# A change to a kernel

A Trainium2 kernel in Tile. Each change is traced through the code before it is run; then its result is given, and at the end why.

## The inputs

The reference program's inputs, by name, type and shape:

~~~text
L0_attn_hidden_states: float32 [1, 2048, 128]
L0_attn_Wi: float32 [128, 128]
L0_attn_Wg: float32 [128, 128]
L0_attn_Wo: float32 [128, 128]
L0_attn_A_diag: float32 [128]
L0_attn_B_param: float32 [128, 128, 2]
L0_attn_C_param: float32 [128, 128, 2]
L0_attn_D: float32 [128]
L0_attn_dt: float32 [128]
L0_attn_norm_weight: float32 [128]
L0_ffn_Wg: float32 [128, 128]
L0_ffn_bg: float32 [128]
L0_ffn_We: float32 [8, 128, 128]
L0_ffn_be: float32 [8, 128]
L1_attn_W_qkv: float32 [128, 384]
L1_attn_b_qkv: float32 [384]
L1_attn_W_o: float32 [128, 128]
L1_attn_b_o: float32 [128]
L1_ffn_Wqkv: float32 [6, 128, 3072]
L1_ffn_q_scale: float32 [6, 64]
L1_ffn_k_scale: float32 [6, 64]
L1_ffn_Wo: float32 [6, 1024, 128]
L1_ffn_ln_g: float32 [6, 128]
L1_ffn_ln_b: float32 [6, 128]
L1_ffn_W1: float32 [6, 128, 682]
L1_ffn_b1: float32 [6, 682]
L1_ffn_W2: float32 [6, 341, 128]
L1_ffn_b2: float32 [6, 128]
~~~

## The kernel

This version passes the check below. Parts that the changes do not touch are left out, as marked.

~~~python
import math
from contextlib import ExitStack
import numpy as np
import concourse.bass as bass
import concourse.tile as tile
from concourse import mybir
from concourse.masks import make_identity
F32 = mybir.dt.float32
BF16 = mybir.dt.bfloat16
I32 = mybir.dt.int32
AF = mybir.ActivationFunctionType
ALU = mybir.AluOpType
AX = mybir.AxisListType
PSUM = bass.MemoryType.PSUM
P = 128
T = 2048
NT = T // P
G = 4
NG = NT // G
GW = G * P
EPS = 1e-5
NEG = -1e30
EXPERTS = 8
HEADS1 = 16
HD1 = P // HEADS1
NGRP = 4
DEPTH = 6
HEADS = 16
HD = 64
INNER = HEADS * HD
NPAIR = HEADS // 2
WIN = 32
# ... lines 33 to 36 left out
CL = 16
NCH = T // CL
PAD = NCH // 2
def _bc(ap, shape):
    return ap.unsqueeze(len(shape) - 1).to_broadcast(shape)
class InOrder:
    def __init__(self, tc, engine):
        self._tc, self._engine = tc, engine
    def __getattr__(self, name):
        call = getattr(self._engine, name)
        def run(*args, **kw):
            return self._tc.keep_in_program_order(call(*args, **kw))
        return run
class Kernel:
    def __init__(self, tc, args):
        self.tc = tc
        self.nc = tc.nc
        self.a = args
    def constants(self, pool):
        nc = self.nc
        self.ident = pool.tile([P, P], F32, name="ident")
        make_identity(nc, self.ident)
        self.ident16 = pool.tile([P, P], BF16, name="ident16")
        nc.vector.tensor_copy(self.ident16, self.ident)
        self.mhalf = pool.tile([P, HEADS], F32, name="mhalf")
        nc.gpsimd.memset(self.mhalf, -0.5)
        self.ones_row = pool.tile([1, P], F32, name="ones_row")
        nc.vector.memset(self.ones_row, 1.0)
    def rsqrt(self, pool, y, x, shape, tag):
        nc = self.nc
        half = pool.tile(shape, I32, name=f"{tag}_half", tag=f"{tag}_half")
        nc.vector.tensor_single_scalar(half, x.bitcast(I32), 1, op=ALU.logical_shift_right)
        nc.vector.tensor_scalar(y.bitcast(I32), half, -1.0, float(0x5F3759DF), ALU.mult, ALU.add)
        for _ in range(3):
            t = pool.tile(shape, F32, name=f"{tag}_nt", tag=f"{tag}_nt")
# ... lines 72 to 78 stand in the diff
            st = pool.tile([P, 6], F32, name="ln_st")
            nc.vector.bn_stats(st, x[:, g * G + j, :])
            nc.vector.bn_aggr(mv[:, j, :], st)
        var = pool.tile([P, G], F32, name="ln_var")
# ... lines 83 to 89 stand in the diff
                h, x[:, g * G + j, :], mv[:, j, 0:1], r[:, j : j + 1], ALU.subtract, ALU.mult
            )
            nc.tensor.transpose(pt[:, j * P : (j + 1) * P], h, self.ident)
        nc.scalar.copy(hT, pt)
    def stage1(self, x):
        nc, tc, a = self.nc, self.tc, self.a
        with ExitStack() as ctx:
            w = ctx.enter_context(tc.tile_pool(name="s1w", bufs=1))
            keep = ctx.enter_context(tc.tile_pool(name="s1keep", bufs=1))
            pool = ctx.enter_context(tc.tile_pool(name="s1", bufs=3))
            psum = ctx.enter_context(tc.tile_pool(name="s1p", bufs=8, space=PSUM))
            w4 = w.tile([P, 3, P], F32, name="w_igo")
            nc.scalar.dma_start(w4, a["w0"])
            wi, wg, wo = w4[:, 0, :], w4[:, 1, :], w4[:, 2, :]
            bt = w.tile([P, 2, P], F32, name="bt")
            nc.scalar.dma_start(bt, a["bt"])
            ct = w.tile([P, 2, P], F32, name="ct")
            nc.scalar.dma_start(ct, a["ct"])
            vec = w.tile([P, 4], F32, name="vec0")
            nc.scalar.dma_start(vec, a["vec0"])
            nc.vector.tensor_scalar_mul(ct[:, 1, :], ct[:, 1, :], -1.0)
            diag_d = w.tile([P, P], F32, name="diag_d")
            nc.vector.tensor_scalar_mul(diag_d, self.ident, vec[:, 2:3])
            nc.vector.tensor_scalar_mul(wo, wo, vec[:, 3:4])
            npow = int(math.log2(T // 2)) + 1
            am = w.tile([P, 1], F32, name="am")
            nc.vector.tensor_scalar_max(am, vec[:, 0:1], 0.0)
# ... lines 117 to 119 left out
            nc.vector.tensor_tensor(dta, dt, am, ALU.mult)
            den = w.tile([P, 1], F32, name="den")
            nc.vector.tensor_scalar(den, dta, dt, 1.0, ALU.mult, ALU.add)
            pw = w.tile([P, npow, 4], F32, name="pw")
            nc.vector.reciprocal(pw[:, 0, 0:1], den)
            nc.vector.tensor_copy(pw[:, 0, 3:4], pw[:, 0, 0:1])
            nc.vector.tensor_scalar(pw[:, 0, 1:2], dta, pw[:, 0, 0:1], -1.0, ALU.mult, ALU.mult)
            nc.vector.tensor_scalar_mul(pw[:, 0, 2:3], dt, pw[:, 0, 0:1])
            for k in range(npow - 1):
                tr = w.tile([P, 1], F32, name=f"tr{k}")
                nc.vector.tensor_tensor(tr, pw[:, k, 0:1], pw[:, k, 3:4], ALU.add)
                off = w.tile([P, 1], F32, name=f"off{k}")
                nc.vector.tensor_tensor(off, pw[:, k, 1:2], pw[:, k, 2:3], ALU.mult)
                for i in (0, 3):
                    nc.vector.scalar_tensor_tensor(
                        pw[:, k + 1, i : i + 1], pw[:, k, i : i + 1], pw[:, k, i : i + 1], off,
                        ALU.mult, ALU.add,
# ... lines 137 to 142 left out
            while n < CL:
                for c in range(2):
                    t = w.tile([P, n], F32, name=f"rt{k}{c}")
                    nc.vector.tensor_scalar_mul(t, rows[:, 1, 0:n], pw[:, k, 2 + c : 3 + c])
                    nc.vector.scalar_tensor_tensor(
                        rows[:, c, n : 2 * n], rows[:, 0, 0:n], pw[:, k, c : c + 1], t,
                        ALU.mult, ALU.add,
# ... lines 150 to 152 left out
            xsT = keep.tile([P, T], F32, name="xsT")
            gate = keep.tile([P, NT, P], F32, name="gate")
            f1 = keep.tile([P, CL, 2, NCH], F32, name="f1")
            ys = keep.tile([P, CL, 2, NCH], F32, name="ys")
            yo = keep.tile([P, 2, NCH, CL], F32, name="yo")
            cpg = GW // CL
            for g in range(NG):
                hT = pool.tile([P, GW], F32, name="hT")
                self.norm_transposed(pool, psum, x, g, hT)
                px = psum.tile([P, GW], F32, name="px", tag="b")
                nc.tensor.matmul(px, lhsT=wi, rhs=hT, start=True, stop=True)
                xs_g = xsT[:, g * GW : (g + 1) * GW]
                nc.scalar.copy(xs_g, px)
                for c in range(2):
                    pb = psum.tile([P, GW], F32, name="pb", tag="b")
# ... lines 168 to 173 left out
                pg = psum.tile([P, G, P], F32, name="pg", tag="b")
                for j in range(G):
                    nc.tensor.matmul(
                        pg[:, j, :], lhsT=hT[:, j * P : (j + 1) * P], rhs=wg, start=True, stop=True
# ... lines 178 to 180 left out
                nc.vector.tensor_tensor(gate[:, g * G : (g + 1) * G, :], pg, sg, ALU.mult)
            zp = [keep.tile([P, 2, PAD + NCH], F32, name=f"zp{i}") for i in range(2)]
            yp = [keep.tile([P, 2, PAD + NCH], F32, name=f"yp{i}") for i in range(2)]
# ... lines 184 to 187 left out
            for l in range(1, CL):
                t = pool.tile([P, 2, NCH], F32, name="zt")
                nc.vector.scalar_tensor_tensor(t, ys[:, l - 1], m12, f1[:, l], ALU.mult, ALU.add)
                zn = pool.tile([P, 2, NCH], F32, name="zn") if l < CL - 1 else zp[0][:, :, PAD:]
                nc.vector.scalar_tensor_tensor(zn, z, s_, t, ALU.mult, ALU.add)
                nc.vector.scalar_tensor_tensor(ys[:, l], zn, dt, ys[:, l - 1], ALU.mult, ALU.add)
                z = zn
            nc.vector.tensor_copy(yp[0][:, :, PAD:], ys[:, CL - 1])
            cur, step, k = 0, 1, int(math.log2(CL))
            while step < NCH:
                zc, yc, zn, yn = zp[cur], yp[cur], zp[1 - cur], yp[1 - cur]
                lo, hi = PAD - step, PAD + NCH - step
                for row, (old, new) in enumerate(((zc, zn), (yc, yn))):
                    t = pool.tile([P, 2, NCH], F32, name="dt_")
                    nc.vector.scalar_tensor_tensor(
                        t, zc[:, :, lo:hi], pw[:, k, 2 * row : 2 * row + 1], old[:, :, PAD:],
                        ALU.mult, ALU.add,
                    )
                    nc.vector.scalar_tensor_tensor(
                        new[:, :, PAD:], yc[:, :, lo:hi], pw[:, k, 2 * row + 1 : 2 * row + 2], t,
                        ALU.mult, ALU.add,
                    )
                cur, step, k = 1 - cur, 2 * step, k + 1
            cz = zp[cur][:, :, PAD - 1 : PAD - 1 + NCH]
            cy = yp[cur][:, :, PAD - 1 : PAD - 1 + NCH]
            for l in range(CL):
                t = pool.tile([P, 2, NCH], F32, name="ct_")
                nc.vector.scalar_tensor_tensor(
                    t, cz, rows[:, 0, l : l + 1], ys[:, l], ALU.mult, ALU.add
                )
                nc.vector.scalar_tensor_tensor(
                    yo[:, :, :, l], cy, rows[:, 1, l : l + 1], t, ALU.mult, ALU.add
                )
            yf = yo.rearrange("p c k l -> p c (k l)")
            for g in range(NG):
                po = psum.tile([P, G, P], F32, name="po", tag="b")
                for j in range(G):
                    cols = bass.ts(g * G + j, P)
                    nc.tensor.matmul(po[:, j, :], lhsT=yf[:, 0, cols], rhs=ct[:, 0, :], start=True, stop=False)
                    nc.tensor.matmul(po[:, j, :], lhsT=yf[:, 1, cols], rhs=ct[:, 1, :], start=False, stop=False)
                    nc.tensor.matmul(po[:, j, :], lhsT=xsT[:, cols], rhs=diag_d, start=False, stop=True)
                sq = pool.tile([P, G, P], F32, name="osq")
                nc.scalar.activation(sq, po, AF.Square)
                ss = pool.tile([P, G], F32, name="oss")
                nc.vector.reduce_sum(ss, sq, axis=AX.X)
                nc.vector.tensor_scalar(ss, ss, 1.0 / P, EPS, ALU.mult, ALU.add)
# ... lines 234 to 236 left out
                nc.vector.tensor_tensor(u, po, gate[:, g * G : (g + 1) * G, :], ALU.mult)
                pu = psum.tile([P, GW], F32, name="pu", tag="b")
                for j in range(G):
                    nc.tensor.transpose(pu[:, j * P : (j + 1) * P], u[:, j, :], self.ident)
                uT = pool.tile([P, GW], F32, name="uT")
                nc.scalar.copy(uT, pu)
                pr = psum.tile([P, G, P], F32, name="pr", tag="b")
                for j in range(G):
                    nc.tensor.matmul(
                        pr[:, j, :], lhsT=uT[:, j * P : (j + 1) * P], rhs=wo, start=True, stop=True
                    )
                for j in range(G):
                    xt = x[:, g * G + j, :]
                    nc.vector.scalar_tensor_tensor(xt, pr[:, j, :], r[:, j : j + 1], xt, ALU.mult, ALU.add)
# ... lines 251 to 261 left out
    def stage2(self, x):
        nc, tc, a = self.nc, self.tc, self.a
        with ExitStack() as ctx:
            w = ctx.enter_context(tc.tile_pool(name="s2w", bufs=1))
            pool = ctx.enter_context(tc.tile_pool(name="s2", bufs=2))
            psum = ctx.enter_context(tc.tile_pool(name="s2p", bufs=4, space=PSUM))
            psum_e = ctx.enter_context(tc.tile_pool(name="s2e", bufs=2, space=PSUM))
            wg, bg, we, be = self.w2
            base = 1024
            iota = w.tile([P, P], F32, name="iota")
            nc.gpsimd.iota(iota, pattern=[[1, P]], base=-base, channel_multiplier=0, allow_small_or_imprecise_dtypes=True)
            iota_e = w.tile([P, EXPERTS], F32, name="iota_e")
            nc.gpsimd.iota(iota_e, pattern=[[1, EXPERTS]], base=0, channel_multiplier=0, allow_small_or_imprecise_dtypes=True)
            iota_b = iota.unsqueeze(1).to_broadcast([P, G, P])
            iota_eb = iota_e.unsqueeze(1).to_broadcast([P, G, EXPERTS])
            wef = we.rearrange("p e f -> p (e f)")
            for g in range(NG):
                hT = pool.tile([P, GW], F32, name="hT1")
                self.norm_transposed(pool, psum, x, g, hT)
                pl = psum.tile([P, G, P], F32, name="pl", tag="b")
                for j in range(G):
                    nc.tensor.matmul(pl[:, j, :], lhsT=hT[:, j * P : (j + 1) * P], rhs=wg, start=True, stop=False)
                    nc.tensor.matmul(pl[:, j, :], lhsT=self.ones_row, rhs=bg, start=False, stop=True)
                mx = pool.tile([P, G], F32, name="mx")
                nc.vector.reduce_max(mx, pl, axis=AX.X)
                lx = pool.tile([P, G, P], F32, name="lx")
                nc.vector.tensor_tensor(lx, pl, _bc(mx, [P, G, P]), ALU.subtract)
                ex = pool.tile([P, G, P], F32, name="ex")
                nc.scalar.activation(ex, lx, AF.Exp)
                prob = pool.tile([P, G], F32, name="prob")
                nc.vector.reduce_sum(prob, ex, axis=AX.X)
                nc.vector.reciprocal(prob, prob)
                nc.vector.scalar_tensor_tensor(lx, lx, 0.0, iota_b, ALU.is_ge, ALU.mult)
                idx = pool.tile([P, G], F32, name="idx")
                nc.vector.tensor_reduce(idx, lx, axis=AX.X, op=ALU.min)
                idi = pool.tile([P, G], I32, name="idi")
                nc.vector.tensor_scalar_add(idi, idx, float(base))
# ... lines 299 to 301 left out
                nc.vector.tensor_tensor(wt, iota_eb, _bc(idx, [P, G, EXPERTS]), ALU.is_equal)
                nc.vector.tensor_tensor(wt, wt, _bc(prob, [P, G, EXPERTS]), ALU.mult)
                for j in range(G):
                    pe = psum_e.tile([P, EXPERTS, P], F32, name="pe")
                    pef = pe.rearrange("p e f -> p (e f)")
                    for h in range(2):
                        cols = bass.ts(h, 512)
                        nc.tensor.matmul(pef[:, cols], lhsT=hT[:, j * P : (j + 1) * P], rhs=wef[:, cols], start=True, stop=False)
                        nc.tensor.matmul(pef[:, cols], lhsT=self.ones_row, rhs=be[:, cols], start=False, stop=True)
                    sel = pool.tile([P, EXPERTS, P], F32, name="sel")
                    nc.vector.scalar_tensor_tensor(
                        sel, pe, 0.0, _bc(wt[:, j, :], [P, EXPERTS, P]), ALU.max, ALU.mult
                    )
                    ye = pool.tile([P, P], F32, name="ye")
                    nc.vector.reduce_sum(ye, sel.rearrange("p e f -> p f e"), axis=AX.X)
                    xt = x[:, g * G + j, :]
                    nc.gpsimd.tensor_tensor(xt, xt, ye, ALU.add)
    def load3(self, w):
        nc, a = self.nc, self.a
        wqk = w.tile([P, 2, NGRP, P], F32, name="wqk")
        nc.sync.dma_start(wqk, a["wqk1"])
        bqk = w.tile([P, 2, NGRP], F32, name="bqk")
        nc.sync.dma_start(bqk, a["bqk1"])
        wv = w.tile([P, P], F32, name="wv1")
        nc.sync.dma_start(wv, a["L1_attn_W_qkv"][:, 2 * P : 3 * P])
        bv = w.tile([1, P], F32, name="bv1")
        nc.sync.dma_start(bv, a["bv1"])
        wo = w.tile([P, P], F32, name="wo1")
        nc.sync.dma_start(wo, a["L1_attn_W_o"])
        bo = w.tile([P, 1], F32, name="bo1")
        nc.sync.dma_start(bo, a["bo1"])
        self.w3 = wqk, bqk, wv, bv, wo, bo
    def stage3(self, x, xT):
        nc, tc, a = self.nc, self.tc, self.a
        scale = HD1 ** -0.5
        with ExitStack() as ctx:
            w = ctx.enter_context(tc.tile_pool(name="s3w", bufs=1))
            keep = ctx.enter_context(tc.tile_pool(name="s3keep", bufs=1))
# ... lines 340 to 370 stand in the diff
                nc.vector.tensor_copy(
# ... lines 372 to 505 stand in the diff
        for i in range(3):
            cols = slice(i * INNER, (i + 1) * INNER)
            nc.sync.dma_start(wqkv[:, cols], a["L1_ffn_Wqkv"][l, :, cols])
        wo = w.tile([P, NPAIR, P], F32, name="wo4")
        nc.sync.dma_start(wo, a["L1_ffn_Wo"][l].rearrange("(a p) c -> p a c", p=P))
        w1 = w.tile([P, 2 * FFI], F32, name="w1")
        nc.sync.dma_start(w1, a["L1_ffn_W1"][l])
        w2 = w.tile([P, 3, P], F32, name="w2")
        for i, (c0, cn) in enumerate(FCH):
            nc.sync.dma_start(w2[0:cn, i, :], a["L1_ffn_W2"][l, c0 : c0 + cn, :])
        qks = w.tile([P, 4, HD], F32, name="qks")
        nc.sync.dma_start(qks, a["qks"][l].partition_broadcast(P))
        self.w4[l] = wqkv, wo, w1, w2, qks
    def stage4(self, x3T, out):
        nc, tc, a = self.nc, self.tc, self.a
        with ExitStack() as ctx:
            const = ctx.enter_context(tc.tile_pool(name="s4c", bufs=1))
            pool = ctx.enter_context(tc.tile_pool(name="s4", bufs=2))
            pool3 = ctx.enter_context(tc.tile_pool(name="s43", bufs=3))
            wk = ctx.enter_context(tc.tile_pool(name="s4wk", bufs=12))
            psum = ctx.enter_context(tc.tile_pool(name="s4b", bufs=4, space=PSUM))
            rot = const.tile([P, NT, 4, 32], F32, name="rot")
            nc.sync.dma_start(rot, a["rot"])
            carry = const.tile([P, 1], F32, name="carry")
            nc.sync.dma_start(carry, a["carry"])
            vec = const.tile([P, DEPTH, 9], F32, name="vec4")
            nc.sync.dma_start(vec, a["vec4"])
            mask = const.tile([P, 2 * WIN], BF16, name="mask4")
            mask0 = const.tile([P, 2 * WIN], BF16, name="mask40")
            nc.gpsimd.memset(mask, 0.0)
            for i in range(NWIN):
                m = mask[i * WIN : (i + 1) * WIN, :]
                nc.gpsimd.affine_select(
                    m, m, pattern=[[1, 2 * WIN]], compare_op=ALU.is_ge, fill=NEG, base=0, channel_multiplier=-1
                )
                nc.gpsimd.affine_select(
                    m, m, pattern=[[-1, 2 * WIN]], compare_op=ALU.is_ge, fill=NEG, base=WIN, channel_multiplier=1
                )
            nc.gpsimd.tensor_copy(mask0, mask)
            nc.gpsimd.memset(mask0[0:WIN, 0:WIN], NEG)
            mean_w = const.tile([P, P], F32, name="mean_w")
            nc.vector.memset(mean_w, 1.0 / P)
            s4 = [const.tile([P, T + 1], F32, name=f"s4_{i}") for i in range(2)]
# ... lines 549 to 553 left out
            for g in range(NG):
                cols = slice(g * GW, (g + 1) * GW)
                xc = pool.tile([P, GW], F32, name="xc")
                pr = self.norm_columns(xc, x3T[:, cols], mean_w, pool, psum)
                for h in range(2):
                    rs = slice(64 * h, 64 * h + 64)
                    nc.vector.tensor_tensor(
                        s4[0][rs, g * GW + h : (g + 1) * GW + h], xc[rs], pr[rs], ALU.mult
                    )
            pe, dve, act, gps, sp = (InOrder(tc, e) for e in (nc.tensor, nc.vector, nc.scalar, nc.gpsimd, nc.sync))
            st = [{} for _ in range(DEPTH * NT + 1)]
            ff = [{} for _ in range(DEPTH * NG)]
            def big(name):
                return psum.tile([P, 2, 512], F32, name=name, tag="big")
            def table(t):
                l, i = divmod(t, NT)
# ... lines 570 to 575 left out
                gps.tensor_tensor(
                    tab.rearrange("p n (h d) -> p n h d", h=2),
                    rot[:, i].unsqueeze(2).to_broadcast([P, 4, 2, 32]),
                    qks.rearrange("p n (h d) -> p n h d", h=2),
                    ALU.mult,
# ... lines 581 to 583 left out
            def project(t, s):
                l, i = divmod(t, NT)
# ... lines 586 to 595 left out
            def rotate(t, s):
                s_ = st[t]
                ps, tab = s_.pop(("ps", s)), s_["tab"]
                rq = pool.tile([P, INNER], F32, name=f"rot_a{s}")
                dve.tensor_tensor(
                    rq.rearrange("p (h d) -> p h d", d=HD),
                    ps.rearrange("p a (h d) -> p (a h) d", d=HD),
                    tab[:, 2 * s, :].unsqueeze(1).to_broadcast([P, HEADS, HD]),
                    ALU.mult,
                )
                rb = wk.tile([P, INNER], F32, name="rot_b", tag="wk")
                dve.tensor_tensor(
                    rb.rearrange("p (h e d) -> p h e d", e=2, d=32),
                    ps.rearrange("p a (h e d) -> p (a h) e d", e=2, d=32)[:, :, ::-1, :],
                    tab[:, 2 * s + 1, :].rearrange("p (e d) -> p e d", e=2).unsqueeze(1).to_broadcast([P, HEADS, 2, 32]),
                    ALU.mult,
                )
                s_["rq", s], s_["rb", s] = rq, rb
            def rotate_sum(t, s):
                rq = st[t]["rq", s]
                gps.tensor_tensor(rq, rq, st[t].pop(("rb", s)), ALU.add)
            def squares(t, s):
                sq = st[t].pop(("sq", s))
                dve.reduce_sum(st[t]["ss"][:, s, :], sq.rearrange("p (h d) -> p h d", d=HD), axis=AX.X)
            def norms(t):
                s_ = st[t]
                ss = s_.pop("ss")
                gps.tensor_scalar_max(ss, ss, 1e-24)
                rn = pool3.tile([P, 2, HEADS], F32, name="rn")
                gps.tensor_tensor(rn, ss, self.mhalf.unsqueeze(1).to_broadcast([P, 2, HEADS]), ALU.pow)
                s_["rn"] = rn
            def normed(t):
                v = st[t]["rq", 1].rearrange("p (h d) -> p h d", d=HD)
                gps.tensor_tensor(v, v, _bc(st[t]["rn"][:, 1, :], [P, HEADS, HD]), ALU.mult)
            def project_v(t):
                l, i = divmod(t, NT)
                wv = self.w4[l][0][:, 2 * INNER :].rearrange("p (a h d) -> p a h d", h=2, d=HD)
                pv = big("pv4")
                for h in range(2):
                    pe.matmul(pv[:, h, :], lhsT=s4[0][:, i * P : (i + 1) * P], rhs=wv[:, :, h, :], start=True, stop=True)
                vt, old = vts[t % 2], vts[1 - t % 2]
                vw = pool.tile([P, NWIN, NPAIR, HD + 1], F32, name="vw")
                for h in range(2):
                    if i:
                        sp.dma_start(vw[64 * h : 64 * h + 32, 0], old[P - WIN :, h])
                    else:
                        gps.memset(vw[64 * h : 64 * h + 32, 0], 0.0)
                act.copy(
                    vt.rearrange("p h n d -> p (h n) d")[:, :, 0:HD], pv.rearrange("p h (n d) -> p (h n) d", d=HD)
                )
                for w in range(NWIN):
                    for h in range(2):
                        for e in range(2):
                            if w + 1 - e < NWIN:
                                rs = slice(64 * h + 32 * e, 64 * h + 32 * e + 32)
                                sp.dma_start(vw[rs, w + 1 - e], vt[w * WIN : (w + 1) * WIN, h])
                st[t]["vw"] = vw
            def turn(t):
                i, s_ = t % NT, st[t]
                qT = wk.tile([P, NPAIR, P], F32, name="qT", tag="wk")
                kT = s_.pop("kT", None)
                if kT is None:
                    kT = pool3.tile([P, NPAIR, WIN + P], F32, name="kT")
                    gps.memset(kT[:, :, 0:WIN], 0.0)
                for s in range(2):
                    rq = s_.pop(("rq", s))
                    pt = big("pt")
                    pn = pt.rearrange("p a (n c) -> p (a n) c", c=P)
                    for n in range(NPAIR):
                        pe.transpose(pn[:, n, :], rq[:, n * P : (n + 1) * P], self.ident)
                    act.copy(qT if s == 0 else kT[:, :, WIN:], pn)
                s_["qT"], s_["kT"] = qT, kT
            def pass_on(t):
                if t % NT + 1 < NT:
                    kn = pool3.tile([P, NPAIR, WIN + P], F32, name="kT")
                    gps.tensor_scalar_mul(kn[:, :, 0:WIN], st[t]["kT"][:, :, P:], carry)
                    st[t + 1]["kT"] = kn
            def scores(t):
                s_ = st[t]
                qT, kT = s_.pop("qT"), s_.pop("kT")
                sc = big("sc4").rearrange("p h (n k) -> p h n k", k=2 * WIN)
                mk = mask0 if t % NT == 0 else mask
                for h in range(2):
                    pe.matmul(
                        sc[:, h], lhsT=self.ident16, rhs=mk.unsqueeze(1).to_broadcast([P, NPAIR, 2 * WIN]),
                        start=True, stop=False,
                    )
                for n in range(NPAIR):
                    for k in range(NWIN):
                        for h in range(2):
                            pe.matmul(
                                sc[k * WIN : (k + 1) * WIN, h, n, :],
                                lhsT=qT[64 * h : 64 * h + 64, n, k * WIN : (k + 1) * WIN],
                                rhs=kT[64 * h : 64 * h + 64, n, k * WIN : (k + 2) * WIN],
# ... lines 690 to 692 left out
                s_["sc"] = sc
            def shift(t):
                s_ = st[t]
                sc = s_.pop("sc").rearrange("p h n k -> p (h n) k")
                mx = pool.tile([P, HEADS], F32, name="mx4")
                dve.reduce_max(mx, sc, axis=AX.X)
                sm = wk.tile([P, HEADS, 2 * WIN], F32, name="sm", tag="wk")
                dve.tensor_tensor(sm, sc, _bc(mx, [P, HEADS, 2 * WIN]), ALU.subtract)
                gps.tensor_tensor(
                    sm.rearrange("p (h n) k -> p h n k", h=2),
                    sm.rearrange("p (h n) k -> p h n k", h=2),
                    _bc(s_.pop("rn")[:, 0, :].rearrange("p (n h) -> p h n", h=2), [P, 2, NPAIR, 2 * WIN]),
                    ALU.mult,
                )
                s_["sm"] = sm
            def expo(t):
                s_ = st[t]
                sm = s_.pop("sm")
                ex = wk.tile([P, NPAIR, 2, 2 * WIN], F32, name="ex4", tag="wk")
                act.activation(
                    ex.rearrange("p n h k -> p h n k"), sm.rearrange("p (h n) k -> p h n k", h=2), AF.Exp
                )
                s_["ex"] = ex
            def flip(t):
                ex = st[t].pop("ex")
                pt = big("ptp").rearrange("p a (n c) -> p (a n) c", c=P)
                for n in range(NPAIR):
                    pe.transpose(pt[:, n, :], ex[:, n].rearrange("p h k -> p (h k)"), self.ident)
                pT = wk.tile([P, NPAIR, P], F32, name="pT", tag="wk")
                act.copy(pT, pt)
                st[t]["pT"] = pT
            def weigh(t):
                pT, vw = st[t].pop("pT"), st[t].pop("vw")
                o = wk.tile([P, NPAIR, 2, HD], F32, name="o4", tag="wk")
                pos = []
                for f in range(2):
                    po = big("po4").rearrange("p h (n d) -> p h n d", d=P)
                    for n4 in range(4):
                        n = 4 * f + n4
                        for k in range(NWIN):
                            for h in range(2):
                                rs = slice(64 * h, 64 * h + 64)
                                pe.matmul(
                                    po[k * WIN : (k + 1) * WIN, h, n4, 0 : HD + 1],
                                    lhsT=pT[rs, n, k * WIN : (k + 1) * WIN],
                                    rhs=vw[rs, k, n, :],
                                    start=True,
                                    stop=True,
                                )
                    pos.append(po)
                for f, po in enumerate(pos):
                    rd = pool.tile([P, 2, 4], F32, name="rd4")
                    dve.reciprocal(rd, po[:, :, :, HD])
                    dve.tensor_tensor(
                        o[:, 4 * f : 4 * f + 4].rearrange("p n h d -> p h n d"),
                        po[:, :, :, 0:HD],
                        _bc(rd, [P, 2, 4, HD]),
                        ALU.mult,
                    )
                st[t]["o"] = o
            def turn_o(t):
                o = st[t].pop("o")
                pt = big("pto4").rearrange("p a (n c) -> p (a n) c", c=P)
# ... lines 756 to 760 left out
            def mix(t):
                wo = self.w4[t // NT][1]
# ... lines 763 to 767 left out
            def take(t):
                i, px = t % NT, st[t].pop("px")
                for h in range(2):
                    rs = slice(64 * h, 64 * h + 64)
                    cols = slice(i * P + h, (i + 1) * P + h)
# ... lines 773 to 794 left out
            def ff_norm(g):
                xc, r, vc = ff[g]["xc"], ff[g].pop("r"), vec[:, g // NG]
                pr = big("prb")[:, 0]
# ... lines 798 to 818 left out
            def ff_down(g):
# ... lines 820 to 825 left out
                for h in range(2):
                    rs = slice(64 * h, 64 * h + 64)
                    cols = slice(g % NG * GW + h, (g % NG + 1) * GW + h)
# ... lines 829 to 846 left out
            last = DEPTH * NT
# ... lines 848 to 857 left out
    def norm_columns(self, y, x, mean_w, pool, psum):
# ... lines 859 to 873 left out
        pr = psum.tile([P, GW], F32, name="prb", tag="big")
# ... lines 875 to 880 left out
    def store(self, s, x3T, out, pool, psum):
        nc = self.nc
        o = out.rearrange("b (n p) d -> p (b n) d", p=P)
        for g in range(NG):
# ... lines 885 to 890 left out
            pt = psum.tile([P, G, P], F32, name="pst", tag="big")
# ... lines 892 to 896 left out
    def run(self, out):
        nc, tc = self.nc, self.tc
        with ExitStack() as ctx:
# ... lines 900 to 904 left out
            with tc.tile_pool(name="xpool", bufs=1) as xp:
# ... lines 906 to 916 left out
def _tables():
    f = np.float32
    half = np.arange(0, HD, 2, dtype=f)
# ... lines 920 to 922 left out
    base = ((half + f(0.4 * HD)) / f(1.4 * HD)).astype(np.float64)
    power = (np.arange(T) % P) / (WIN // 2)
    scale = base[None, :] ** power[:, None]
# ... lines 926 to 930 left out
def _layouts(x):
# ... lines 932 to 947 left out
    wqk = np.zeros((P, 2, NGRP, 4, 32), f)
    wqk[..., :HD1] = x["L1_attn_W_qkv"][:, : 2 * P].reshape(P, 2, NGRP, 4, HD1)
    got["wqk1"] = wqk.reshape(P, 2, NGRP, P)
    bqk = np.zeros((2, NGRP, 4, 32), f)
    bqk[..., :HD1] = x["L1_attn_b_qkv"][: 2 * P].reshape(2, NGRP, 4, HD1)
    bqk[1, ..., HD1] = 1.0
# ... lines 954 to 957 left out
    qs, ks = x["L1_ffn_q_scale"], x["L1_ffn_k_scale"]
# ... lines 959 to 982 left out
~~~

## The check

Each version is built for the chip and then run in the instruction-level simulator with its race detector on. The run must end, and the outputs must be finite and agree with the reference within bounds. A version can fail by a data race, a semaphore race, a deadlock, NaN or inf, wrong values, a read of memory that it has not written, or a refusal by the build. The simulator fills memory that was never written with NaN and refuses most reads of bytes that still belong to an earlier tile. Tile gives a tile its slot at its first write; tiles of one tag take their slots in the order in which the code first writes them, while other ready work may be reordered; a deadlock over slots is found when the kernel is built. The race detector takes semaphore waits and drains, with what follows from them, as order. Queue order serves between TensorE's matmuls and transposes, except in the row-tile case below; on another engine it does not order a compute instruction's write after an earlier compute instruction's read, whatever the distance. It also counts as data races, when nothing orders them, two engines on one PSUM bank and 32-partition quadrant, reads included; two matmuls from different row tiles of one tiling mode into one bank and quadrant; and two Pool instructions in which different Q7 cores both read or both write the same 16 partitions, the cores being counted from each operand's start partition. A wait on an engine's compute instruction covers its earlier compute instructions. Most reads of SBUF or PSUM bytes last written under another tensor's name are refused, padding included.

## Change 1, to the kernel above

~~~diff
--- before.py
+++ after.py
@@ -72,7 +72,7 @@
             nc.vector.tensor_tensor(t, y, y, ALU.mult)
             nc.vector.scalar_tensor_tensor(t, t, -0.5, x, ALU.mult, ALU.mult)
             nc.vector.scalar_tensor_tensor(y, t, 1.5, y, ALU.add, ALU.mult)
-    def norm_transposed(self, pool, psum, x, g, hT):
+    def norm_transposed(self, pool, psum, x, g, hT, tag="b"):
         nc = self.nc
         mv = pool.tile([P, G, 2], F32, name="ln_mv")
         for j in range(G):
@@ -83,7 +83,7 @@
         nc.vector.tensor_scalar_add(var, mv[:, :, 1], EPS)
         r = pool.tile([P, G], F32, name="ln_r")
         self.rsqrt(pool, r, var, [P, G], "ln")
-        pt = psum.tile([P, GW], F32, name="ln_pt", tag="b")
+        pt = psum.tile([P, GW], F32, name="ln_pt", tag=tag)
         for j in range(G):
             h = pool.tile([P, P], F32, name="ln_h")
             nc.vector.tensor_scalar(
@@ -340,31 +340,30 @@
             pool = ctx.enter_context(tc.tile_pool(name="s3", bufs=2))
             pp = ctx.enter_context(tc.tile_pool(name="s3pp", bufs=3))
             psum = ctx.enter_context(tc.tile_pool(name="s3p", bufs=1, space=PSUM))
-            psum_s = ctx.enter_context(tc.tile_pool(name="s3s", bufs=3, space=PSUM))
+            psum_s = ctx.enter_context(tc.tile_pool(name="s3s", bufs=7, space=PSUM))
+            pe, dve, act, gps = (InOrder(tc, e) for e in (nc.tensor, nc.vector, nc.scalar, nc.gpsimd))
             wqk, bqk, wv, bv, wo, bo = self.w3
             nc.vector.tensor_scalar_mul(bqk[:, 0, :], bqk[:, 0, :], scale)
-            mask_q = w.tile([P, P], BF16, name="mask_q")
-            nc.gpsimd.memset(mask_q, 0.0)
+            mask = w.tile([P, P], BF16, name="mask_q")
+            nc.gpsimd.memset(mask, 0.0)
             nc.gpsimd.affine_select(
-                mask_q, mask_q, pattern=[[-1, P]], compare_op=ALU.is_ge, fill=NEG, base=0, channel_multiplier=1
-            )
-            mask_k = w.tile([P, P], BF16, name="mask_k")
-            nc.gpsimd.memset(mask_k, 0.0)
-            nc.gpsimd.affine_select(
-                mask_k, mask_k, pattern=[[1, P]], compare_op=ALU.is_ge, fill=NEG, base=0, channel_multiplier=-1
+                mask, mask, pattern=[[-1, P]], compare_op=ALU.is_ge, fill=NEG, base=0, channel_multiplier=1
             )
             hT = keep.tile([P, T], F32, name="hT3")
             kT = keep.tile([P, NGRP, T], F32, name="kT3")
             va = keep.tile([P, NT, HEADS1, 32], F32, name="va")
             nc.gpsimd.memset(va, 0.0)
             nc.gpsimd.memset(va[:, :, :, HD1], 1.0)
-            nm = keep.tile([P, NT, P], F32, name="nm")
-            nc.gpsimd.memset(nm, 0.0)
+            nms = [keep.tile([P, G, P], F32, name=f"nm{i}") for i in range(2)]
+            for nm in nms:
+                nc.gpsimd.memset(nm, 0.0)
             ao = keep.tile([P, NT, P], F32, name="ao")
-            for g in range(NG):
+            def bank(name):
+                return psum_s.tile([P, GW], F32, name=name, tag="sc")
+            def prepare(g):
                 hg = hT[:, g * GW : (g + 1) * GW]
-                self.norm_transposed(pool, psum, x, g, hg)
-                pv = psum.tile([P, G, P], F32, name="pv", tag="m")
+                self.norm_transposed(pool, psum_s, x, g, hg, "sc")
+                pv = bank("pv").rearrange("p (j c) -> p j c", c=P)
                 for j in range(G):
                     nc.tensor.matmul(pv[:, j, :], lhsT=hg[:, j * P : (j + 1) * P], rhs=wv, start=True, stop=False)
                     nc.tensor.matmul(pv[:, j, :], lhsT=self.ones_row, rhs=bv, start=False, stop=True)
@@ -372,134 +371,202 @@
                     va[:, g * G : (g + 1) * G, :, 0:HD1], pv.rearrange("p j (h d) -> p j h d", d=HD1)
                 )
                 for grp in range(NGRP):
-                    pk = psum_s.tile([P, GW], F32, name="pk", tag="sc")
+                    pk = bank("pk")
                     nc.tensor.matmul(pk, lhsT=wqk[:, 1, grp, :], rhs=hg, start=True, stop=True)
                     nc.scalar.activation(
                         kT[:, grp, g * GW : (g + 1) * GW], pk, AF.Identity, bias=bqk[:, 1, grp : grp + 1]
                     )
-            qas = {}
-            def maxima(grp):
-                q = pool.tile([P, T], F32, name="qT3")
-                for g in range(NG):
-                    pq = psum.tile([P, GW], F32, name="pq", tag="m")
-                    nc.tensor.matmul(
-                        pq, lhsT=wqk[:, 0, grp, :], rhs=hT[:, g * GW : (g + 1) * GW], start=True, stop=True
-                    )
-                    nc.scalar.activation(
-                        q[:, g * GW : (g + 1) * GW], pq, AF.Identity, bias=bqk[:, 0, grp : grp + 1], scale=scale
-                    )
-                for qt in range(NT):
-                    n = qt // G + 1
-                    mx = pool.tile([P, 4, NG], F32, name="mx3")
+            for g in range(NG):
+                prepare(g)
+            blocks = [(grp, qc if grp % 2 == 0 else NG - 1 - qc) for grp in range(NGRP) for qc in range(NG)]
+            size = [sum(P * (qt + 1) for qt in range(G * qc, G * qc + G)) for _, qc in blocks]
+            ends = [sum(size[: i + 1]) for i in range(len(size))]
+            qs, late = {}, []
+            def later(n, step):
+                late.append([n, step])
+            def pass_unit():
+                for x_ in late:
+                    x_[0] -= 1
+                while late and late[0][0] <= 0:
+                    late.pop(0)[1]()
+            def maxima(b):
+                grp, qc = blocks[b]
+                if b % NG == 0:
+                    qs[grp] = pool.tile([P, T], F32, name="qT3")
+                q = qs[grp]
+                cols = slice(qc * GW, (qc + 1) * GW)
+                pq = bank("pq")
+                pe.matmul(pq, lhsT=wqk[:, 0, grp, :], rhs=hT[:, cols], start=True, stop=True)
+                act.activation(q[:, cols], pq, AF.Identity, bias=bqk[:, 0, grp : grp + 1], scale=scale)
+                nm = nms[b % 2]
+                for j in range(G):
+                    qt = G * qc + j
+                    chunks = [(c, min(GW, qt * P - c)) for c in range(0, qt * P, GW)]
+                    mx = pool.tile([P, 4, NG + 1], F32, name="mx3")
+                    def part(pr, ch, qt=qt, mx=mx, chunks=chunks):
+                        c, wd = chunks[ch]
+                        for jj in range(2):
+                            h = 2 * pr + jj
+                            r = slice(32 * h, 32 * h + 32)
+                            sc = bank("sc1")
+                            pe.matmul(
+                                sc[:, :wd], lhsT=q[r, qt * P : (qt + 1) * P], rhs=kT[r, grp, c : c + wd],
+                                start=True, stop=True,
+                            )
+                            dve.reduce_max(mx[:, h, ch : ch + 1], sc[:, :wd], axis=AX.X)
+                    for ch, (_, wd) in enumerate(chunks):
+                        yield wd, part, ch
+                    def diagonal(pr, _, qt=qt, mx=mx, n=len(chunks), j=j):
+                        if pr:
+                            return
+                        sc = bank("sc1d").rearrange("p (h k) -> p h k", k=P)
+                        pe.matmul(
+                            sc, lhsT=self.ident16, rhs=mask.unsqueeze(1).to_broadcast([P, 4, P]), start=True, stop=False
+                        )
+                        for h in range(4):
+                            r = slice(32 * h, 32 * h + 32)
+                            pe.matmul(
+                                sc[:, h], lhsT=q[r, qt * P : (qt + 1) * P], rhs=kT[r, grp, qt * P : (qt + 1) * P],
+                                start=False, stop=h == 3,
+                            )
+                        dve.reduce_max(mx[:, :, n], sc, axis=AX.X)
+                        dve.tensor_reduce(
+                            nm[:, j, :].rearrange("p (h s) -> p h s", s=32)[:, :, HD1],
+                            mx[:, :, 0 : n + 1], axis=AX.X, op=ALU.max, negate=True,
+                        )
+                    yield P, diagonal, 0
+                def finish():
+                    pt = bank("ptm")
+                    for j in range(G):
+                        pe.transpose(pt[:, j * P : (j + 1) * P], nm[:, j, :], self.ident)
+                    dve.tensor_tensor(q[:, cols], q[:, cols], pt, ALU.add)
+                yield 0, finish, None
+            def attend(b):
+                grp, qc = blocks[b]
+                q = qs[grp]
+                av = psum.tile([P, GW], F32, name="av")
+                last = G * qc + G - 1
+                held = []
+                def weigh(kt, lo, ex):
+                    for h in range(4):
+                        pe.matmul(
+                            av[32 * h : 32 * h + 32, lo:], lhsT=va[:, kt, 4 * grp + h, :], rhs=ex[:, h, lo:],
+                            start=kt == 0, stop=kt == last,
+                        )
+                for kt in range(last + 1):
+                    lo = max(0, kt - G * qc) * P
+                    def part(pr, first, kt=kt, lo=lo):
+                        if first:
+                            held.append((kt, lo, pp.tile([P, 4, GW], F32, name="ex3")))
+                        ex = held[-1][2]
+                        for jj in range(2):
+                            h = 2 * pr + jj
+                            r = slice(32 * h, 32 * h + 32)
+                            sc = bank("sc2")
+                            pe.matmul(
+                                sc[:, lo:], lhsT=kT[r, grp, kt * P : (kt + 1) * P],
+                                rhs=q[r, qc * GW + lo : (qc + 1) * GW], start=True, stop=True,
+                            )
+                            act.activation(ex[:, h, lo:], sc[:, lo:], AF.Exp)
+                        if first:
+                            if len(held) > 1:
+                                weigh(*held.pop(0))
+                        elif kt >= G * qc:
+                            e = ex[:, :, lo : lo + P]
+                            gps.affine_select(
+                                e, e, pattern=[[0, 4], [1, P]], compare_op=ALU.is_ge, fill=0.0, base=0,
+                                channel_multiplier=-1,
+                            )
+                    yield GW - lo, part, None
+                def close():
+                    weigh(*held.pop(0))
+                    avs = pool.tile([P, GW], F32, name="avs", tag="av")
+                    act.copy(avs, av)
+                    def back():
+                        pt = bank("pta").rearrange("p (j h s) -> p j h s", h=4, s=32)
+                        for j in range(G):
+                            pe.transpose(
+                                pt[:, j].rearrange("p h s -> p (h s)"), avs[:, j * P : (j + 1) * P], self.ident
+                            )
+                        rd = pool.tile([P, G, 4], F32, name="rd")
+                        dve.reciprocal(rd, pt[:, :, :, HD1])
+                        dve.tensor_tensor(
+                            ao[:, qc * G : (qc + 1) * G, 32 * grp : 32 * grp + 32].rearrange(
+                                "p j (h d) -> p j h d", d=HD1
+                            ),
+                            pt[:, :, :, 0:HD1],
+                            _bc(rd, [P, G, 4, HD1]),
+                            ALU.mult,
+                        )
+                        if grp == NGRP - 1:
+                            later(1, lambda: out_a(qc))
+                    later(1, back)
+                yield 0, close, None
+            def out_a(g):
+                pt = bank("pto")
+                for j in range(G):
+                    pe.transpose(pt[:, j * P : (j + 1) * P], ao[:, g * G + j, :], self.ident)
+                aoT = pool.tile([P, GW], F32, name="aoT", tag="av")
+                act.copy(aoT, pt)
+                def out_b():
+                    po = bank("po3")
+                    pe.matmul(po, lhsT=wo, rhs=aoT, start=True, stop=False)
+                    for j in range(G):
+                        pe.matmul(
+                            po[:, j * P : (j + 1) * P], lhsT=x[:, g * G + j, :], rhs=self.ident, start=False,
+                            stop=j == G - 1,
+                        )
+                    act.activation(xT[:, g * GW : (g + 1) * GW], po, AF.Identity, bias=bo)
+                later(1, out_b)
+            def stream(make):
+                for b in range(len(blocks)):
+                    yield from ((b, *u) for u in make(b))
+            ms, ats = stream(maxima), stream(attend)
+            done, found = 0, set()
+            def step_m(unit, pr):
+                b, wd, part, arg = unit
+                part(pr, arg)
+            def next_m():
+                nonlocal done
+                for u in ms:
+                    if u[3] is None:
+                        def end(u=u):
+                            u[2]()
+                            found.add(u[0])
+                        later(1, end)
+                        continue
+                    done += u[1]
+                    return u
+                return None
+            def wanted(b, c):
+                nxt = ends[min(b + 1, len(ends) - 1)]
+                return ends[b] + 2 * GW + (nxt - ends[b]) * c / size[b]
+            ahead = next_m()
+            b_now, c_now = -1, 0
+            for b, wd, part, _ in ats:
+                if wd == 0:
+                    part()
+                    continue
+                if b != b_now:
+                    b_now, c_now = b, 0
+                while ahead is not None and done - ahead[1] < wanted(b, c_now) - GW:
                     for pr in range(2):
-                        for ch in range(n):
-                            wd = min(GW, (qt + 1) * P - ch * GW)
-                            sc = psum_s.tile([P, 2, GW], F32, name="sc1", tag="sc")
-                            for jj in range(2):
-                                r = 32 * (2 * pr + jj)
-                                nc.tensor.matmul(
-                                    sc[:, jj, :wd],
-                                    lhsT=q[r : r + 32, qt * P : (qt + 1) * P],
-                                    rhs=kT[r : r + 32, grp, ch * GW : ch * GW + wd],
-                                    start=True,
-                                    stop=ch < n - 1,
-                                )
-                            if ch == n - 1:
-                                for jj in range(2):
-                                    nc.tensor.matmul(
-                                        sc[:, jj, wd - P : wd], lhsT=self.ident16, rhs=mask_q, start=False, stop=True
-                                    )
-                            nc.vector.reduce_max(mx[:, 2 * pr : 2 * pr + 2, ch], sc[:, :, :wd], axis=AX.X)
-                            yield
-                    nc.vector.tensor_reduce(
-                        nm[:, qt, :].rearrange("p (j s) -> p j s", s=32)[:, :, HD1],
-                        mx[:, :, 0:n], axis=AX.X, op=ALU.max, negate=True,
-                    )
-                for g in range(NG):
-                    pt = psum.tile([P, GW], F32, name="ptm", tag="m")
-                    for j in range(G):
-                        nc.tensor.transpose(pt[:, j * P : (j + 1) * P], nm[:, g * G + j, :], self.ident)
-                    cols = slice(g * GW, (g + 1) * GW)
-                    nc.vector.tensor_tensor(q[:, cols], q[:, cols], pt, ALU.add)
-                qas[grp] = q
-            def attend(grp):
-                q = qas[grp]
-                for qc in range(NG):
-                    av = psum.tile([P, GW], F32, name="av", tag="b")
-                    last = G * qc + G - 1
-                    late = None
-                    def weigh(kt, pr, lo, ex):
-                        for jj in range(2):
-                            j = 2 * pr + jj
-                            nc.tensor.matmul(
-                                av[32 * j : 32 * j + 32, lo:],
-                                lhsT=va[:, kt, 4 * grp + j, :],
-                                rhs=ex[:, jj, lo:],
-                                start=kt == 0,
-                                stop=kt == last,
-                            )
-                    for kt in range(last + 1):
-                        lo = max(0, kt - G * qc) * P
-                        for pr in range(2):
-                            sc = psum_s.tile([P, 2, GW], F32, name="sc2", tag="sc")
-                            diag = kt >= G * qc
-                            for jj in range(2):
-                                r = 32 * (2 * pr + jj)
-                                nc.tensor.matmul(
-                                    sc[:, jj, lo:],
-                                    lhsT=kT[r : r + 32, grp, kt * P : (kt + 1) * P],
-                                    rhs=q[r : r + 32, qc * GW + lo : (qc + 1) * GW],
-                                    start=True,
-                                    stop=not diag,
-                                )
-                            if diag:
-                                for jj in range(2):
-                                    nc.tensor.matmul(
-                                        sc[:, jj, lo : lo + P], lhsT=self.ident16, rhs=mask_k, start=False, stop=True
-                                    )
-                            ex = pp.tile([P, 2, GW], F32, name="ex3")
-                            nc.scalar.activation(ex[:, :, lo:], sc[:, :, lo:], AF.Exp)
-                            if late is not None:
-                                weigh(*late)
-                            late = (kt, pr, lo, ex)
-                            yield
-                    weigh(*late)
-                    avs = pool.tile([P, GW], F32, name="avs")
-                    nc.vector.tensor_copy(avs, av)
-                    pt = psum.tile([P, G, 4, 32], F32, name="pta", tag="m")
-                    for j in range(G):
-                        nc.tensor.transpose(
-                            pt[:, j].rearrange("p h s -> p (h s)"), avs[:, j * P : (j + 1) * P], self.ident
-                        )
-                    rd = pool.tile([P, G, 4], F32, name="rd")
-                    nc.vector.reciprocal(rd, pt[:, :, :, HD1])
-                    nc.vector.tensor_tensor(
-                        ao[:, qc * G : (qc + 1) * G, 32 * grp : 32 * grp + 32].rearrange(
-                            "p j (h d) -> p j h d", d=HD1
-                        ),
-                        pt[:, :, :, 0:HD1],
-                        _bc(rd, [P, G, 4, HD1]),
-                        ALU.mult,
-                    )
-            for _ in maxima(0):
-                pass
-            for grp in range(NGRP):
-                runs = [attend(grp)] + ([maxima(grp + 1)] if grp + 1 < NGRP else [])
-                while runs:
-                    runs = [r for r in runs if next(r, r) is not r]
-            for g in range(NG):
-                pt = psum.tile([P, GW], F32, name="pto", tag="m")
-                for j in range(G):
-                    nc.tensor.transpose(pt[:, j * P : (j + 1) * P], ao[:, g * G + j, :], self.ident)
-                aoT = pool.tile([P, GW], F32, name="aoT")
-                nc.vector.tensor_copy(aoT, pt)
-                po = psum.tile([P, GW], F32, name="po3", tag="b")
-                nc.tensor.matmul(po, lhsT=wo, rhs=aoT, start=True, stop=False)
-                for j in range(G):
-                    nc.tensor.matmul(
-                        po[:, j * P : (j + 1) * P], lhsT=x[:, g * G + j, :], rhs=self.ident, start=False, stop=j == G - 1
-                    )
-                nc.scalar.activation(xT[:, g * GW : (g + 1) * GW], po, AF.Identity, bias=bo)
+                        step_m(ahead, pr)
+                    pass_unit()
+                    ahead = next_m()
+                while b not in found:
+                    pass_unit()
+                pair = ahead is not None and done - ahead[1] < wanted(b, c_now)
+                for half in range(2):
+                    if pair:
+                        step_m(ahead, half)
+                    part(1 - half, half == 0)
+                pass_unit()
+                if pair:
+                    ahead = next_m()
+                c_now += wd
+            while late:
+                pass_unit()
     def load4(self, l):
         nc, a, w = self.nc, self.a, self.pool4
         wqkv = w.tile([P, 3 * INNER], F32, name="wqkv")
~~~

### Trace

1. Hunks in order.
- `norm_transposed` gains `tag="b"`; `ln_pt` takes that tag.
- Stage 3 pools: `s3s` goes from 3 to 7 bufs; `InOrder` wrappers `pe, dve, act, gps` are added.
- `mask_k` is removed; `mask_q` is held as `mask`.
- `nm` [P,16,128] becomes two tiles `nm0`, `nm1` [P,4,128].
- `bank(name)` gives [P,512] fp32 tiles of tag "sc"; `prepare(g)` uses it for `pv`, `pk`, and passes tag "sc" for `ln_pt`.
- `maxima(b)` works per block (grp, qc): `pq`, `sc1` per head, a new `diagonal` with `sc1d` viewed [P,4,128], `mx3` [P,4,5], `finish` with `ptm`.
- `attend(b)`: `av` in `s3p`, `sc2` per head, `ex3` [P,4,512], masking by `gps.affine_select`, `avs` under tag "av".
- `out_a`, `out_b` are deferred through `later`; a Python driver interleaves the two streams.

2. PSUM space. Every `bank` tile is 512 × 4 B = 2 KiB, one bank; 7 bufs make 7 banks. In `s3p` (bufs=1) the tags "m" and "b" are no longer used; only `av` [P,512] remains. 7 + 1 = 8 banks, which fits if no outer PSUM pool is open; most of `run` is left out. Stages 1 and 2 keep the default tag "b".

3. SBUF growth per partition. `ex3` goes from 3 × 4 KiB to 3 × 8 KiB, +12 KiB. `nm` goes from 8 KiB to 2 × 2 KiB, −4 KiB. `avs` and `aoT` share one tag, 2 × 2 KiB in place of 4 × 2 KiB, −4 KiB. `ln_*` is unchanged. Net about +4 KiB; the total cannot be formed from the printed lines.

4. `prepare`. Each tile is written by TensorE and read by one engine: `ln_pt` by ScalarE, `pv` by VectorE, `pk` by ScalarE. In `pv` the groups for j = 0..3 open and close one after another, so a later `start=True` clears bits only of finished columns. Six tiles per g, none held past its reader.

5. The first units of `maxima(0)`, block (0, 0). `size[0]` = 128 × (1+2+3+4) = 1280, `ends[0]` = 1280. `next_m()` runs the `pq` matmul and the activation into `q[:, 0:512]`. With j = 0, qt = 0, `range(0, 0, GW)` is empty, so `chunks` is empty and the first unit is `(P, diagonal, 0)`, done = 128. For b = 0, `wanted(0, 0) - GW` = 1280 + 1024 − 512 = 1792 > 0, so `step_m(ahead, 0)` traces `diagonal` before anything else of the streams.

6. `diagonal`, the matmuls. `sc = bank("sc1d")` is one tile, one bank; `sc[:, h]` is columns 128h..128h+127 on all 128 partitions.
- First matmul: `lhsT=self.ident16`, 128 rows, 512 columns, `start=True`; it sets the bits on the whole bank.
- h = 0: `lhsT=q[0:32, 0:128]`, `rhs=kT[0:32, ...]`, output columns 0..127.
- h = 1: operands on partitions 32..63, columns 128..255.
- h = 2, 3: partitions 64..95 and 96..127, columns 256..511.
The Trainium skill, "TensorE: Matmul & The Clock Gate", states that the row of a matmul's tile position comes from the start partition of `lhsT` and `rhs`, and that K=32 matmuls in distinct row groups run concurrently, a few ns apart. So the four are row tiles 0, 32, 64, 96 of one tiling mode, K=32 and M=128. Each output covers partitions 0..127, all four quadrants, of the same bank.

7. Is anything ordering those four? They are consecutive TensorE instructions with no other engine's access between them. `pe` is `InOrder`, whose `keep_in_program_order` fixes the position in the queue, and the check accepts queue order between TensorE's matmuls and transposes except across row tiles of one tiling mode in one bank and quadrant. No wait or drain is written in the loop; `dve.reduce_max(mx[:, :, n], sc, ...)` waits only after all four. The Trainium skill, "PSUM — Partial Sum Buffer", states that different row tiles may not access one bank at the same time, that software must synchronise them, and that disjoint columns of a bank and quadrant still collide. The removed code kept them apart: `sc1` was [P,2,512], `jj` = 0 and 1 landed in two banks, and the other pair took another tile. The new tile drops that. This is the listed race: matmuls from different row tiles into one bank and quadrant, first between h = 0 and h = 1 at qt = 0, and again in all 64 diagonals.

8. Off-diagonal `part`. Each head calls `bank("sc1")` for itself, so row tiles write different live tiles. A slot comes round again and may then take another row tile, but the new write waits on the old tile's reader, which waited on the old matmul. For qt = 5: chunks (0,512), (512,128), n = 2; `mx[:, h, 0:2]` is written by both `pr`, column 2 by the diagonal, and `mx[:, :, 0:3]` is fully written. For qt = 15: 1920 columns, 4 chunks, n = 4, inside NG + 1 = 5. The closure's `part` default arguments bind qt, mx, chunks.

9. `attend`. `sc2` is again one bank per head. `part(1, True)` allocates `ex`, writes heads 2, 3 and weighs the older entry; `held[-1]` is still the current one when `part(0, False)` writes heads 0, 1 and masks. `affine_select` keeps f − p ≥ 0 over `ex[:, :, lo:lo+P]`, query ≥ key, in SBUF, with input and output on the same partitions. `weigh` uses `lhsT` of 128 rows and outputs at partitions 32h: column tiles in different quadrants of `av`, legal together. kt = 0 has lo = 0, so `start` covers all 512 columns. At most two `ex3` tiles are held of three. Unmasked scores above the diagonal now enter Exp with the shift of the masked maximum; overflow would need a gap near 88, and the select replaces those entries with 0.0.

10. Driver. `finish` is deferred one unit; `while b not in found` drains it. `nm[b % 2]` is rewritten two blocks later, after `finish(b)` is traced, since every block has at least 4 diagonal units. `qT3` has 2 slots: the tile of grp + 2 is needed only after `attend` of grp is long traced. For grp 3 the order is qc = 3, 2, 1, 0, and `out_a(qc)` follows `back`, with groups 0..2 of `ao` written earlier. Tag "av" tiles are read one unit after their write, and the tag has two slots. No cycle appears.

11. Weighing. Space, written-before-read and slot counts close as far as printed, with the SBUF total open. The four K=32 matmuls of `diagonal` into one bank are unordered on every schedule and are met at the very first unit of `maxima(0)`, ahead of any possible overflow in Exp. The forecast is a data race in the form of a PSUM bank conflict on `sc1d`.

Verdict before the run: it fails with a data race (chance of passing: 6 in 100).

### Result

The version failed with a data race.

~~~text
PsumBankConflict: PSUM bank conflict (core 0): PE WRITE(sc1d_1676) and the earlier PE WRITE(sc1d_1676) both use PSUM bank 3, partitions 0-31, and nothing orders them: the earlier instruction is PE instruction #304 and engine PE is only synchronized with PE instructions through #301. PSUM collision: two Tensor Engine matmuls from different row tiles (stationary operands at SBUF partitions 0 and 32, tiling mode 32x128) write the same PSUM bank quadrant (partitions 0-127 and 0-127) without ordering. The PE array runs different row tiles of one tiling mode concurrently; on trn2 this is NRT error 1004 (PSUM_COLLISION) at 4 or more fp32 columns per matmul and silently wrong sums at 1-2 columns.
Prior Instruction I-1678 :  PE Matmult wait:S[Activation_49]>=50 out=[dt.float32@sc1d_1676_set:[[512, 128], [1, 128]]] in=[dt.float32@kT3_1393_set:[[8192, 32], [1, 128]], dt.float32@qT3_1670_set:[[2048, 32], [1, 128]]] start_tensor_calc=False stop_tensor_calc=False tile_size=(32, 128) tile_position=(0, 0) 
Current Instruction I-1679 :  PE Matmult out=[dt.float32@sc1d_1676_set+128:[[512, 128], [1, 128]]] in=[dt.float32@kT3_1393_set+262144:[[8192, 32], [1, 128]], dt.float32@qT3_1670_set+65536:[[2048, 32], [1, 128]]] start_tensor_calc=False stop_tensor_calc=False tile_size=(32, 128) tile_position=(32, 0) 
~~~

## Trying a fix

Steps 6 and 7 found it: PE instruction #304, I-1678, is head 0 at tile_position (0, 0), and I-1679 is head 1 at (32, 0). Both write `sc1d_1676` in bank 3, unordered. Each head needs its own bank, as `part` already gives `sc1`.

~~~diff
--- before.py
+++ after.py
@@ -418,17 +418,16 @@
                         yield wd, part, ch
                     def diagonal(pr, _, qt=qt, mx=mx, n=len(chunks), j=j):
-                        if pr:
+                        for jj in range(2):
+                            h = 2 * pr + jj
+                            r = slice(32 * h, 32 * h + 32)
+                            sc = bank("sc1d")
+                            pe.matmul(sc[:, :P], lhsT=self.ident16, rhs=mask, start=True, stop=False)
+                            pe.matmul(
+                                sc[:, :P], lhsT=q[r, qt * P : (qt + 1) * P], rhs=kT[r, grp, qt * P : (qt + 1) * P],
+                                start=False, stop=True,
+                            )
+                            dve.reduce_max(mx[:, h, n : n + 1], sc[:, :P], axis=AX.X)
+                        if pr == 0:
                             return
-                        sc = bank("sc1d").rearrange("p (h k) -> p h k", k=P)
-                        pe.matmul(
-                            sc, lhsT=self.ident16, rhs=mask.unsqueeze(1).to_broadcast([P, 4, P]), start=True, stop=False
-                        )
-                        for h in range(4):
-                            r = slice(32 * h, 32 * h + 32)
-                            pe.matmul(
-                                sc[:, h], lhsT=q[r, qt * P : (qt + 1) * P], rhs=kT[r, grp, qt * P : (qt + 1) * P],
-                                start=False, stop=h == 3,
-                            )
-                        dve.reduce_max(mx[:, :, n], sc, axis=AX.X)
                         dve.tensor_reduce(
                             nm[:, j, :].rearrange("p (h s) -> p h s", s=32)[:, :, HD1],
~~~

Each `sc1d` bank now sees the 128-row mask matmul and one row tile; reuse of a slot waits for its `reduce_max`. The driver calls `pr` 0 then 1, so `mx` is complete before `tensor_reduce`. Two banks per call fit the seven, and no space is added. The message names no conflict between the mask matmul and head 0. The risk left is a later fault in `attend` or the output, never reached before. Chance of passing: 85 in 100.

The patched version passed the check.

The pass confirms that a bank per head keeps the row tiles apart in all 64 diagonals, and that the outputs, which rest on `attend`, agree with the reference; the patched version was not run on a chip. A wait between the row tiles would also have met the rule, so a bank per head is one cure and not the only one. The patch cures the fault. Its price per diagonal is four mask matmuls, four `reduce_max` calls and four tiles of tag "sc", in place of one of each; the change's streams stay. Other printed lines need no mending for this fault.

## Why change 1 failed

The deciding rule is from the Trainium skill, "PSUM — Partial Sum Buffer": different row tiles may not access one bank at the same time, and software must synchronise them. Before the change, `sc1` [P, 2, GW] gave each `jj` a bank of its own. A chip would be harmed: the page reports error 1004 at 4 or more fp32 columns, and each of these matmuls writes 128.

The trace in hindsight. Steps 6 and 7 decided it, and they hold.

Steps 2 and 3 left the space open because lines of `run` are left out. The build went through, so the space fits, and it found no slot deadlock, which bears out "No cycle appears" in step 10. The failing run had not tested that step's order of `finish` and `nm`; the patched version kept that order and passed.

Step 9's doubt, unmasked scores entering Exp, did no harm to the checked outputs: `attend` is unchanged in the patched version. That speaks for the check's inputs, not for a larger gap.

To carry over. When a change packs several heads' matmul outputs into one PSUM tile, read the start partition of each `lhsT` and `rhs`: operands of one tiling mode that start in different row tiles, such as 32-row operands at partitions 0 and 32, must not write one bank and 32-partition quadrant without a wait or an explicit drain between them, even at disjoint columns.
